# A change to a kernel

A Trainium2 kernel in raw Bass. Each change is traced through the code before it is run; then its result is given, and at the end why.

## The inputs

From the reference program:

~~~python
kernel_name = 'mk_conv_preact_d2_conv_nchw64_07db83'
~~~

The reference program's inputs, by name, type and shape:

~~~text
x: float32 [4, 64, 256, 256]
L0_conv_w_in: float32 [510, 64]
L0_conv_w_dw: float32 [170, 1, 3, 3]
L0_conv_fft_weight: float32 [170, 1, 1, 8, 5]
L0_conv_w_out: float32 [64, 170]
L1_conv_ln1_g: float32 [2, 64]
L1_conv_ln1_b: float32 [2, 64]
L1_conv_lam_re: float32 [2, 64]
L1_conv_lam_im: float32 [2, 64]
L1_conv_B_re: float32 [2, 64, 64]
L1_conv_B_im: float32 [2, 64, 64]
L1_conv_C_re: float32 [2, 64, 128]
L1_conv_C_im: float32 [2, 64, 128]
L1_conv_D: float32 [2, 64]
L1_conv_log_step: float32 [2, 64]
L1_conv_ln2_g: float32 [2, 64]
L1_conv_ln2_b: float32 [2, 64]
L1_conv_ff_enc: float32 [2, 64, 64]
L1_conv_ff_dec: float32 [2, 64, 64]
L1_conv_fusion_w: float32 [64, 128]
L1_conv_fusion_b: float32 [64]
~~~

## The kernel

This version passes the check below. Parts that the changes do not touch are left out, as marked.

~~~python
import concourse.bass as bass
from concourse import mybir
import numpy as np
F32 = mybir.dt.float32
F32R = mybir.dt.float32r
I32 = mybir.dt.int32
ALU = mybir.AluOpType
ACT = mybir.ActivationFunctionType
C, H, W, HID = 64, 256, 256, 170
PX = H * W
NS = 64
T = 8
NG = 16
HL = HID - 128
EPS = 1e-5
NT = 64
# ... lines 17 to 19 left out
NW = 8
W_CONV, W_U, W_G42, W_GATE, W_FR, NWP = 0, 640, 746, 852, 980, 1150
SEMAPHORES = (
# ... lines 23 to 30 stand in the diff
    "kD", "kC", "kTo", "fi_in0", "fi_in1", "fl_in0", "fl_in1", "fq0", "yd", "y", "gl", "x2", "cc", "sr", "w", "tw", "va", "se", "tb",
    "rsb", "bd", "n2", "scanb", "tnb", "tq", "tx", "X1", "X", "av0", "av1", "avs0", "avs1", "ah0", "ah1", "ost", "finv", "finh", "il",
)
class Chain:
    def __init__(self, e, sem):
        self.e, self.sem, self.n = e, sem, 0
# ... lines 37 to 40 left out
def constants():
    k = {}
    basis, sel = [], []
    y, x = np.meshgrid(np.arange(8), np.arange(8), indexing="ij")
    seen = set()
    for kx in range(5):
        for ky in range(8):
            if kx in (0, 4):
# ... lines 49 to 52 left out
                row = np.zeros(40)
# ... lines 54 to 56 left out
            else:
                row = np.zeros(40)
                row[ky * 5 + kx] = 1.0
                alone = False
            ph = 2 * np.pi * (ky * y + kx * x) / 8
            for f in (np.cos,) if alone else (np.cos, np.sin):
                v = f(ph).reshape(64)
                basis.append(v / np.linalg.norm(v))
                sel.append(row)
    R = np.array(basis)
# ... lines 67 to 73 stand in the diff
    k["k_ctr"] = (p[:, None] // 64 == p[None, :] // 64) * ((p[:, None] == p[None, :]) - 1.0 / 64)
    e = np.zeros((128, 4, 32))
    b = np.zeros((4, 32, 4, 4, 128))
    mask = np.zeros((4, 32, 1))
# ... lines 78 to 85 left out
    k["k_E"] = np.concatenate([e.reshape(128, 128), mask.reshape(128, 1), np.kron(np.eye(4), np.ones((32, 1)))], 1)
    k["k_Bc"] = np.concatenate([b.sum(3).reshape(128, 512), np.roll(b.sum(3), 64, 3).reshape(128, 512)], 1)
    k["k_id"] = 1.0 * (p[:, None] % 64 == np.arange(64)[None, :])
    return {n: np.ascontiguousarray(v, dtype=np.float32) for n, v in k.items()}
def build(nc, a, NB):
    offset = [(nc.sbuf_base + 31) // 32 * 32]
    def at(name, shape, dt=F32):
        n = int(np.prod(shape[1:])) * 4
        t = nc.alloc_sbuf_tensor_at(name, shape, dt, offset=offset[0])
        offset[0] += (n + 31) // 32 * 32
        assert offset[0] <= nc.sbuf_usable_end, (name, offset[0])
        return t
# ... lines 98 to 102 left out
    x1h_d = dram("x1h_d", [NB, 2, C, H, 128])
    x1v_d = dram("x1v_d", [NB, 16, 2, C, 2, 128, 8])
    fx_d = dram("fx_d", [NB, 2, NG, 128, 2048])
    fl_d = dram("fl_d", [NB, 2, NG, 128, 2048])
    acc_d = dram("acc_d", [NB, 16, 2, C, 2, 128, 8])
# ... lines 108 to 117 left out
    bias = at("bias", [128, 1])
    g1 = at("g1", [128, 2])
    gn, ga = at("gn", [128, 12]), at("ga", [128, 12])
    pm1 = at("pm1", [128, 128])
    vb, nm = gn[:, 2:3], ga[:, 3:4]
    base = offset[0]
    LW = at("LW", [128, 1819])
    base0 = offset[0]
    cv128 = LW[:, W_CONV:W_U].rearrange("p (a b) -> p a b", a=5)
    Wt, woA, wo42 = LW[:, NWP:1490], LW[:, 1490:1554], LW[0:106, 1554:1682]
    ctr, wd = LW[:, 1682:1810], LW[:, 1810:1819]
    CC = at("CC", [128, 2, 4224])
    off_p = offset[0]
# ... lines 131 to 152 left out
    wdw = at("wdw", [128, 9, HID])
    winT = at("winT", [128, 3 * HID])
    fwT = at("fwT", [40, HID])
    woT = at("woT", [HL, 64])
    sel = at("sel", [40, 128])
# ... lines 158 to 170 left out
    off_s = offset[0]
    offset[0] = off_p
    gin = [[at(f"gin{i}", [128, 2048]) for i in range(2)]]
# ... lines 174 to 190 stand in the diff
    F128 = [at(f"F128{i}", [128, 2, 512]) for i in range(2)]
    F42 = [at(f"F42{i}", [106, 512]) for i in range(2)]
    FP42 = [[at(f"FQ{i}{p}", [106, 512], F32R) for p in range(2)] for i in range(2)]
    WO = [at(f"WO{i}", [106, 128], F32R) for i in range(2)]
    xo = [at(f"xo{i}", [128, 2048]) for i in range(2)]
    x1h = [t[0:64, :].rearrange("c (p r w) -> c p r w", p=2, r=8) for t in xo]
    x1v = [t[64:128, :].rearrange("c (k p v h w) -> c k p v h w", k=16, p=2, v=2, h=4) for t in xo]
# ... lines 198 to 200 left out
    offset[0] = base
    S = [at(f"S{i}", [128, 8194]) for i in range(2)]
# ... lines 203 to 207 left out
    base1 = offset[0]
# ... lines 209 to 213 left out
    offset[0] += 2048
    off_f = offset[0]
    fx = [at(f"fx{i}", [128, 4, 512]) for i in range(2)]
    fp = [[at(f"fp{i}{p}", [128, 4, 512], F32R) for p in range(2)] for i in range(2)]
    off_t = offset[0]
    tt = at("tt", [128, 4, 512])
    Y = [at(f"Y{i}", [128, 2, 512]) for i in range(2)]
    off_e = offset[0]
    offset[0] = base1
# ... lines 223 to 229 left out
    fi, fq = fx[::-1], fp[::-1]
    assert offset[0] <= off_f
    assert offset[0] <= off_t
    offset[0] = off_t
    NW = 8
    tW = at("tW", [128, NW, 512])
    assert offset[0] >= off_e
    off_v = offset[0]
    av = [at(f"av{i}", [128, 2, 128, 8]) for i in range(2)]
# ... lines 239 to 245 stand in the diff
    def meeting(e, k, working=True):
        if working:
# ... lines 248 to 251 left out
    def setup_sp(e):
        for dst, src in [
                (sel[:], a["k_sel"]), (pm1[:], a["k_pm1"]), (C2[:], a["C2"]),
                (ctr, a["k_ctr"]), (En[:], a["k_E"]), (Bc0[:], a["k_Bc"]), (idn[:], a["k_id"]),
                (par[:], a["par"]), (Bt[:], a["Bt"]), (BB[:], a["BB"]), (Ct[:], a["Ct"]), (Dv[:], a["Dv"]),
                (wdw[:], a["wdw"]), (wd, a["wd42"]), (winT[:], a["winT"]), (fwT[:], a["fwT"]), (woT[:], a["woT"][128:HID, :]),
                (woT0[:], a["woT"][0:128, :]), (enc[:], a["enc"]), (decT[:], a["decT"]), (wfT[:], a["wfT"]),
                (fb[:], a["fb"]), (g2[:], a["g2"]), (b2[:], a["b2"]), (g1[:], a["g1"]), (b1[:], a["b1"])]:
            e.dma_start(dst, src).then_inc(sem["ld"], 16)
# ... lines 261 to 265 left out
        for i, c in enumerate((slice(0, 2048), slice(2048, 4096))):
# ... lines 267 to 272 left out
        e.wait_ge(sem["LW"], 1)
        e.wait_ge(sem["LWp"], 1)
        e.dma_start(lw_d, LW[:]).then_inc(sem["kst"], 16)
        e.wait_ge(sem["kst"], 16 * STORES)
    def setup_dve(e, own):
# ... lines 278 to 347 left out
        P = [(pw[:, i, 0, :], pw[:, i, 1, :]) for i in range(9)]
# ... lines 349 to 398 left out
        while m < 512:
            A, B = [tm[:, j, :].rearrange("p (d m) -> p d m", d=2)[:, :, 0:m] for j in range(2)]
# ... lines 401 to 487 left out
        told(e.tensor_copy(Wt[:, HID:2 * HID], ps[5][:, 0:HID]), "LW", 1)
    def setup_pool(e, own):
        def copy(o, v):
            own(e.tensor_scalar(o, v, 1.0, None, ALU.mult))
        e.wait_ge(sem["ld"], 16 * LOADS)
        e.memset(LW[:, 0:1682], 0.0).then_inc(sem["LW0"], 1)
# ... lines 494 to 497 left out
        for j, hf, tap in taps:
            own(e.tensor_tensor(cv128[hf, j, :], winT[hf, HID:HID + 128], wdw[hf, tap, 0:128], ALU.mult))
        for hf, c in ((lo, W_U), (hi, W_U + 64)):
            copy(LW[hf, c:c + HL], winT[hf, HID + 128:2 * HID])
        for hf, c in ((lo, W_G42), (hi, W_G42 + 64)):
# ... lines 503 to 518 left out
    def setup_pe(e):
        e.wait_ge(sem["ld"], 16 * LOADS)
        e.matmul(ps[5][:, 0:HID], sel[:], fwT[:], start=True, stop=True).then_inc(sem["wt"], 1)
        for dr in range(2):
# ... lines 523 to 525 left out
            for lag in range(-7, 8):
                bank, col = divmod((lag + 7) * 64, 512)
# ... lines 528 to 560 left out
    def gn1_sp(e, b, k):
        if k >= 2:
            e.wait_ge(sem["gn1b"], 16 * b + k - 1)
        for h in range(2):
            src = a["x"][b, :, 128 * h + 8 * k:128 * h + 8 * k + 8, :].rearrange("c h w -> c (h w)")
            e.dma_start(gin[b > 0][k % 2][64 * h:64 * h + 64, :], src).then_inc(sem[f"gin{k % 2}"], 16)
    def gn1_dve(e, b, t):
        k, j = divmod(t, 4)
        if j == 0:
            e.wait_ge(sem[f"gin{k % 2}"], 32 * (8 * b + k // 2 + 1))
        ins = e.bn_stats(st1[b > 0][:, t, :], gin[b > 0][k % 2][:, 512 * j:512 * j + 512])
# ... lines 572 to 596 left out
        e.wait_ge(sem["gnx"], n + 1)
    def gn_act(e, n, g):
# ... lines 599 to 604 stand in the diff
        e.wait_ge(sem[f"sth{st % 2}"], 32 * (16 * b + st // 2 + 1))
    def stv_there(e, b, st):
# ... lines 607 to 609 left out
    def load_h_rows(e, b, t):
        if t >= NT:
            return
        e.wait_ge(sem["p2"], NT * b + t + 1)
        if t >= 2:
            e.wait_ge(sem["gate42"], NT * b + t - 1)
        for p in range(2):
            e.dma_start(HH[t % 2][64 * p:64 * p + 64, :, :].bitcast(F32),
                        PP[t % 2][0:64, :, 130 * p:130 * p + 1170].bitcast(F32)).then_inc(sem[f"h{t % 2}"], 16)
    def load_raw(e, b, st):
        lo, hi = (1 if st == 0 else 0), (9 if st == 31 else 10)
# ... lines 621 to 631 stand in the diff
    def l0_sp(e, b):
        if b:
            store_rows(e, b - 1, NG - 2)
# ... lines 635 to 642 stand in the diff
            if b:
# ... lines 644 to 649 stand in the diff
            if b + 1 < NB and st % 2 == 0 and st < 30:
# ... lines 651 to 656 stand in the diff
                load_raw(e, b, st + 3)
            for p in range(2):
                e.dma_start(x1h_d[b, p, :, 8 * st:8 * st + 8, :], x1h[st % 2][:, p, :, :]).then_inc(sem[f"sth{st % 2}"], 16)
            if st == 31:
                e.wait_ge(sem["x1va"], b + 1)
                e.wait_ge(sem["x1vp"], b + 1)
            else:
                e.wait_ge(sem["x1v"], 31 * b + st + 1)
            for p in range(2):
                for v in range(2):
                    e.dma_start(x1v_d[b, :, p, :, v, 4 * st:4 * st + 4, :].rearrange("k c h w -> c k h w"),
                                x1v[st % 2][:, :, p, v, :, :]).then_inc(sem[f"stv{st % 2}"], 16)
            load_h_rows(e, b, 2 * st + 5)
        for st in (30, 31):
            sth_there(e, b, st)
# ... lines 672 to 700 stand in the diff
            m = xr[t % 2][:, :, 64 * i:64 * i + 64]
            for p in range(2):
                ins = e.matmul(ps[i][:], w(p, W_GATE, 128), m, start=(p == 0), stop=(p == 1))
            ins.then_inc(sem["gate"], 1)
        def conv(t, i, blocks):
            if t >= NT:
                return
            if blocks[0] == 0:
                if i == 0:
                    e.wait_ge(sem["p2"], NT * b + t + 1)
                if t:
                    e.wait_ge(sem["fu"], 2 * (NT * b + t - 1) + i + 1)
            col = 64 * i
            if blocks[0] == 2 or i and blocks[0] == 0:
                h_there(e, b, t)
            for j in blocks:
                if j == 4:
                    if i == 0:
                        e.wait_ge(sem["xr"], NT * b + t + 1)
                    m = xr[t % 2][:, :, 64 * i:64 * i + 64]
                    for p in range(2):
                        e.matmul(ps[2 + i][:], w(p, W_CONV + 512, 128), m, start=False, stop=False)
                    continue
                for pw_, px in PARTS:
                    u, v = P[t % 2][px], Hh[t % 2][px]
                    m = (u[:, 0:8, col:col + 64], u[:, 2:10, col + 1:col + 65], v[:, 0:8, col + 2:col + 66],
                         v[:, 1:9, col:col + 64])[j]
                    e.matmul(ps[2 + i][:], w(pw_, W_CONV + 128 * j, 128), m,
                             start=(j == 0 and pw_ == 0 and px == 0), stop=False)
        def pointwise(t, k):
# ... lines 731 to 734 left out
            if t:
                if k < 2:
                    e.wait_ge(sem["ge"], 2 * (NT * b + t - 1) + k + 1)
                else:
                    e.wait_ge(sem["ge42"], NT * b + t)
# ... lines 740 to 742 left out
            ins.then_inc(sem["um"], 1)
        def gate42(t):
            e.wait_ge(sem["uc"], 3 * (NT * b + t) + 3)
            for pw_, px in PARTS:
                ins = e.matmul(ps[5][0:106, :], w(pw_, W_G42, 106), Hh[t % 2][px][:, 1:8:2, 1:129],
                               start=(pw_ == 0 and px == 0), stop=(pw_ == 1))
# ... lines 749 to 772 stand in the diff
            if t < 0:
                return
# ... lines 775 to 851 stand in the diff
                e.wait_ge(sem["fu"], 2 * (NT * b + t - 2) + i + 1)
            e.activation(G[t % 2][:, i, :], ps[i][:], ACT.Gelu).then_inc(sem["ge"], 1)
        def ge42(t):
            e.wait_ge(sem["gate42"], NT * b + t + 1)
            if t >= 2:
                e.wait_ge(sem["fu42"], NT * b + t - 1)
            e.activation(G42[t % 2][:], ps[5][0:106, :], ACT.Gelu).then_inc(sem["ge42"], 1)
        def fh42(t):
            if t < 0:
                return
            e.wait_ge(sem["fu42"], NT * b + t + 1)
            if t >= 2:
                e.wait_ge(sem["wout"], NT * b + t - 1)
            e.activation(FP42[t % 2][0][:], F42[t % 2][:], ACT.Copy).then_inc(sem["fh42"], 1)
        def uc(t, k):
            if t >= NT:
                return
            e.wait_ge(sem["um"], 3 * (NT * b + t) + k + 1)
            if t >= 2 and k == 0:
                e.wait_ge(sem["tap"], 9 * (NT * b + t - 1))
            e.activation(U[t % 2][:, 3 * k:3 * k + 3, :].rearrange("c r w -> c (r w)"), ps[(0, 1, 5)[k]][0:106, 0:390],
                         ACT.Copy).then_inc(sem["uc"], 1)
        def columns(st):
            e.wait_ge(sem["x1"], NT * b + 2 * st + 2)
            if st >= 2:
                stv_there(e, b, st - 2)
            for ph in range(2):
                for pw_ in range(2):
# ... lines 880 to 903 stand in the diff
                ins = e.activation(xr[t % 2][hf], src, ACT.Copy)
            ins.then_inc(sem["xr"], 1)
        if not b:
            wp1(e, b)
# ... lines 908 to 942 stand in the diff
        stv_there(e, b, 29)
        for ph, pw_ in ((0, 0), (0, 1), (1, 0)):
            dst, src = to_columns(31, ph, pw_)
            ins = e.activation(dst, src, ACT.Copy)
        ins.then_inc(sem["x1va"], 1)
    def to_columns(st, ph, pw_):
        return (x1v[st % 2][:, :, ph, pw_, :, :].rearrange("c k h w -> c h k w"),
                x1h[st % 2][:, pw_, :, :].rearrange("c (h p) (k w) -> c p h k w", p=2, w=8)[:, ph])
    def l0_pool(e, own, b):
        if not b:
            pads(e, own, b)
        e.wait_ge(sem["x1"], NT * (b + 1))
        stv_there(e, b, 29)
        dst, src = to_columns(31, 1, 1)
        e.tensor_scalar(dst, src, 1.0, None, ALU.mult).then_inc(sem["x1vp"], 1)
    def pads(e, own, b):
        mean = ga[:, 8:9]
# ... lines 960 to 963 left out
        for i in range(3):
            for hf, c in ((slice(0, 64), 0), (slice(0, 64), 257), (slice(64, 128), 256), (slice(64, 128), 257)):
                own(e.tensor_scalar(raw[i][hf, :, c], mean[hf].to_broadcast([64, 10]), 1.0, None, ALU.mult))
            if i == 0:
                e.tensor_scalar(raw[0][:, 0, :], mean.to_broadcast([128, 258]), 1.0, None, ALU.mult).then_inc(sem["pad"], 1)
        e.drain().then_inc(sem["pad"], 1)
    def wp1(e, b):
        if b:
            e.wait_ge(sem["lw"], 16 * b)
# ... lines 973 to 983 stand in the diff
            return
        st, dt = divmod(t, 2)
        if dt == 0:
            raw_here(e, b, st)
        if t in (0, 2):
            e.wait_ge(sem["pad"], 2 * b + 1 + t // 2)
        if t == 62:
            e.wait_ge(sem["pad31"], b + 1)
        if t >= 2:
            e.wait_ge(sem["gate42"], NT * b + t - 1)
            h_there(e, b, t - 2)
        e.activation(P[t % 2][0][:], raw[st % 3][:, :, 128 * dt:128 * dt + 130], ACT.Identity, bias=nm).then_inc(sem["p1"], 1)
    def l0_dve(e, own, b):
        def p2(t):
            if t >= NT:
                return
            st, dt = divmod(t, 2)
# ... lines 1001 to 1015 stand in the diff
            if t >= 2 and i == 0:
                e.wait_ge(sem["wout"], NT * b + t - 1)
            e.tensor_tensor(F128[t % 2][:, i, :], ps[2 + i][:], G[t % 2][:, i, :], ALU.mult).then_inc(sem["fu"], 1)
        def depthwise(t, taps):
            if t >= NT:
                return
            o = F42[t % 2][:].rearrange("c (a w) -> c a w", a=4)
            for i in taps:
                y, x = divmod(i, 3)
                u = U[t % 2][:, y:y + 7:2, x:x + 128]
                if i == 0:
                    e.wait_ge(sem["uc"], 3 * (NT * b + t) + 3)
                    ins = e.tensor_scalar(o, u, wd[0:106, 0:1], None, ALU.mult)
                else:
                    e.wait_ge(sem["tap"], 9 * (NT * b + t) + i)
                    ins = e.scalar_tensor_tensor(o, u, wd[0:106, i:i + 1], o, ALU.mult, ALU.add)
                ins.then_inc(sem["tap"], 1)
# ... lines 1033 to 1039 stand in the diff
        def fl42(t):
            if t < 0:
                return
            e.wait_ge(sem["fh42"], NT * b + t + 1)
            if t >= 2:
                e.wait_ge(sem["wout"], NT * b + t - 1)
            e.tensor_tensor(FP42[t % 2][1][:], F42[t % 2][:], FP42[t % 2][0][:].bitcast(F32),
                            ALU.subtract).then_inc(sem["fl42"], 1)
        def x1(t):
            if t < 0:
                return
            st, dt = divmod(t, 2)
            e.wait_ge(sem["wout"], NT * b + t + 1)
            if b and t == 0:
                e.wait_ge(sem["finh"], M * b)
            if st >= 2 and dt == 0:
                sth_there(e, b, st - 2)
# ... lines 1057 to 1063 stand in the diff
        def bn(t):
            st, dt = divmod(t, 2)
            if not dt:
# ... lines 1067 to 1069 left out
            e.wait_ge(sem["x1"], NT * b + 2 * st + 2)
            v = x1h[st % 2][:].rearrange("c p r w -> c (p r w)")
            for j in (0, 1) if dt else (2, 3):
                ins = e.bn_stats(st2[:, 4 * st + j, :], v[:, 512 * j:512 * j + 512])
            if t == NT:
                ins.then_inc(sem["bn2"], 1)
# ... lines 1076 to 1093 stand in the diff
            if t == 60:
# ... lines 1095 to 1101 stand in the diff
                fl42(t)
            if b + 1 < NB and t >= 2:
# ... lines 1104 to 1107 left out
        x1(NT - 1)
# ... lines 1109 to 1118 left out
        if b + 1 < NB:
            gn_aggr(e, 2 * b + 2, 128, st1[1], ga, 16 * (b + 2))
# ... lines 1121 to 1123 left out
    def load_x(e, b, d, g):
# ... lines 1125 to 1127 left out
        for p in range(2):
            for odd in range(2):
                src = (x1v_d[b, g, p ^ odd].rearrange("c v (o h) w -> c v o (h w)", o=2) if d else
                       x1h_d[b, p ^ odd, :, 16 * g:16 * g + 16, :].rearrange("c (v o h) w -> c v o (h w)", v=2, o=2))
                dst = xin[g % 2][64 * p:64 * p + 64, :].rearrange("c (v o k) -> c v o k", v=2, o=2)
                e.dma_start(dst[:, :, odd], src[:, :, odd]).then_inc(sem[f"xin{g % 2}"], 16)
# ... lines 1134 to 1184 left out
    def deviations_b(e, own, f, n, done, value, out):
# ... lines 1186 to 1191 left out
        e.tensor_tensor(RD[:].rearrange("k (q c) -> k q c", q=4), rs[:].unsqueeze(1).to_broadcast([128, 4, 128]),
                        own_q.unsqueeze(2).to_broadcast([128, 4, 128]), ALU.mult).then_inc(sem[out], 1)
# ... lines 1194 to 1284 left out
    def pa_act(e, b, d):
        f = phase(b, d)
        def xcsq(g, i):
# ... lines 1288 to 1297 left out
            e.activation(u, x, ACT.Square, bias=vb).then_inc(sem["sq0"], 1)
            if g >= 2:
                e.wait_ge(sem["nn"], M * f + n - 7)
            e.activation(v, x, ACT.Identity, bias=vb).then_inc(sem["sq"], 1)
        def round_(g, i):
# ... lines 1303 to 1308 left out
            e.activation(piece(fp[g % 2][0], i, d), piece(fx[g % 2], i, d), ACT.Copy).then_inc(sem["f1"], 1)
        def blocks(g):
            if g < 0:
                return
            e.wait_ge(sem["rs"], NG * f + g + 1)
            if g:
                e.wait_ge(sem["bc"], M * f + 4 * g)
            for q in range(4):
                ins = e.activation(RD[:, 128 * q:128 * q + 128], rs[:], ACT.Identity, scale=own_q[:, q:q + 1])
            ins.then_inc(sem["rd"], 1)
        e.wait_ge(sem["vb"], b + 1)
        for g in range(NG + 1):
# ... lines 1321 to 1327 left out
            if g < NG:
# ... lines 1329 to 1331 left out
                e.activation(rs[:], ps[2][:, 0:128], ACT.Sqrt, bias=eps[:]).then_inc(sem["sd"], 1)
# ... lines 1333 to 1415 left out
    def pa_pool(e, b, d):
        f = phase(b, d)
        for g in range(NG):
            if g:
                turn_pool(e, f, g - 1, slice(0, 64), 512 * g + 1, d)
# ... lines 1421 to 1448 left out
    def pb_sp(e, b, d):
        f = phase(b, d)
        def load(n):
# ... lines 1452 to 1455 left out
            e.dma_start(fi[n % 2][:].rearrange("p a b -> p (a b)"), fx_d[b, d, order[n]]).then_inc(sem[f"fi_in{n % 2}"], 16)
        def load_v(n):
            if n >= 2:
                e.wait_ge(sem[f"avs{n % 2}"], 16 * (8 * b + (n - 2) // 2 + 1))
            for p, hf in ((0, slice(64, 128)), (1, slice(0, 64))):
                e.dma_start(av[n % 2][hf].rearrange("c v h w -> c (v h w)"),
                            x1v_d[b, order[n], p].rearrange("c v h w -> c (v h w)")).then_inc(sem[f"av{n % 2}"], 16)
        def load_h(n):
            g = order[n]
            for p in range(2):
                if n >= 2:
                    e.wait_ge(sem["il"], M * b + 4 * (n - 2) + 2 * p + 2)
                for v, hf in ((0, slice(64, 128)), (1, slice(0, 64))):
# ... lines 1469 to 1484 left out
        for n in range(NG + 1 if d else NG + 2):
            if 2 <= n + 2 < NG:
                load(n + 2)
            if n == NG - 1:
                if d:
                    ahead_a(e, b, 0)
                elif b + 1 < NB:
                    ahead_0(e, b + 1)
# ... lines 1493 to 1498 left out
                    load_v(n + 1)
            if not d and n >= 2:
# ... lines 1501 to 1507 stand in the diff
                elif n == NG:
                    for t in range(3):
                        load_h_rows(e, b + 1, t)
# ... lines 1511 to 1532 left out
    def fin_v(e, b, m):
        n, s = divmod(m, 4)
# ... lines 1535 to 1540 left out
    def fin_h(e, b, m):
        n, s = divmod(m, 4)
# ... lines 1543 to 1550 left out
    def interleave(e, b, n, i):
        p, v = divmod(i, 2)
# ... lines 1553 to 1556 left out
        hf = slice(64, 128) if v == 0 else slice(0, 64)
        x = ah[n % 2][hf, p, :].rearrange("c (k h w) -> c h k w", k=16, h=8)
        y = oh[64 * p:64 * p + 64].rearrange("c h (k w v) -> c v h k w", k=16, v=2)[:, v]
        e.activation(y, x, ACT.Identity, bias=bias[hf]).then_inc(sem["il"], 1)
    def pb_pe(e, b, d):
# ... lines 1562 to 1564 left out
        def first(m):
            n, s = divmod(m, 4)
# ... lines 1567 to 1582 left out
        def second(m):
            n, s = divmod(m, 4)
# ... lines 1585 to 1635 left out
    def pb_act(e, b, d):
        f = phase(b, d)
        def part(n, s):
# ... lines 1639 to 1642 left out
            e.activation(fq[n % 2][0][:, s, :], fi[n % 2][:, s, :], ACT.Copy).then_inc(sem["fq0"], 1)
        for m in range(M + 2 if d else M + 9):
            n, s = divmod(m, 4)
            if s == 1 and 1 <= n <= NG:
# ... lines 1647 to 1649 left out
                e.activation(rs[:], ps[4][:, 0:128], ACT.Sqrt, bias=eps[:]).then_inc(sem["se"], 1)
# ... lines 1651 to 1662 left out
            if 1 <= m <= M:
# ... lines 1664 to 1666 left out
                e.activation(sr[:, (m - 1) % 4, :], ps[2][:], ACT.Square, bias=cC[:, d:d + 1]).then_inc(sem["sr"], 1)
# ... lines 1668 to 1756 left out
    def vector(e):
# ... lines 1758 to 1761 left out
        gn_dve(e, own, 0, 128, ga, ps[0], ps[1])
# ... lines 1763 to 1768 left out
    def scalar(e):
# ... lines 1770 to 1772 left out
        gn_act(e, 0, ga)
# ... lines 1774 to 1780 left out
    def tensor(e):
# ... lines 1782 to 1784 left out
        gn_pe(e, 0, 128, ga, ps[0], ps[1])
# ... lines 1786 to 1820 left out
def layout(x, L0_conv_w_in, L0_conv_w_dw, L0_conv_fft_weight, L0_conv_w_out, L1_conv_ln1_g, L1_conv_ln1_b,
# ... lines 1822 to 1824 left out
    cat, A = np.concatenate, np.asarray
    def lanes(v):
        return cat([A(v).T, A(v).T], 0)
    def both(v):
        v = A(v)
        return cat([np.tile(v.reshape(1, 128), (128, 1)), lanes(v)], 1)
# ... lines 1831 to 1836 stand in the diff
    bb = pair(L1_conv_B_re, L1_conv_B_im, (1, 0, 2))
    m["BB"] = cat([bb, bb], 0)
    ct = pair(L1_conv_C_re, L1_conv_C_im, (2, 0, 1))
    m["Ct"] = ct
    m["C2"] = cat([np.stack([ct[0:64, :, j], ct[64:128, :, j]], 2) for j in range(2)], 0)
    m["Dv"], m["g1"], m["b1"] = lanes(L1_conv_D), lanes(L1_conv_ln1_g), lanes(L1_conv_ln1_b)
    m["g2"], m["b2"] = lanes(L1_conv_ln2_g), lanes(L1_conv_ln2_b)
    m["wdw"] = np.tile(A(L0_conv_w_dw).reshape(HID, 9).T[None], (128, 1, 1))
    wd = A(L0_conv_w_dw).reshape(HID, 9)[128:HID]
    gap = np.zeros((64 - HL, 9), wd.dtype)
    m["wd42"] = cat([wd, gap, wd, gap], 0)
    m["winT"] = cat([A(L0_conv_w_in).T] * 2, 0)
    m["fwT"] = A(L0_conv_fft_weight).reshape(HID, 40).T
    m["woT"] = A(L0_conv_w_out).T
    m["enc"] = A(L1_conv_ff_enc).transpose(1, 0, 2)
    m["decT"] = A(L1_conv_ff_dec).transpose(2, 0, 1)
    m["wfT"] = A(L1_conv_fusion_w).reshape(64, 2, 64).transpose(2, 1, 0)
    m["fb"] = np.tile(A(L1_conv_fusion_b).reshape(64, 1), (2, 1))
    m.update(constants())
    return {n: np.ascontiguousarray(v) for n, v in m.items()}
def kernel(**inputs):
# ... lines 1858 to 1863 left out
    a["out"] = nc.dram_tensor("out", [NB, C, H, W], F32, kind="ExternalOutput").ap()
    build(nc, a, NB)
    return run_bass_kernel_spmd(nc, [arrays], core_ids=[0]).results[0]["out"]
~~~

## The check

Each version is built for the chip and then run in the instruction-level simulator with its race detector on. The run must end, and the outputs must be finite and agree with the reference within bounds. A version can fail by a data race, a semaphore race, a deadlock, NaN or inf, wrong values, a read of memory that it has not written, or a refusal by the build. The simulator fills memory that was never written with NaN and refuses most reads of bytes that still belong to an earlier tile.

## Change 1, to the kernel above

~~~diff
--- before.py
+++ after.py
@@ -23,8 +23,8 @@
     "ld", "chain_dve", "chain_pool", "eps", "angle", "sine", "BP", "tab", "TB", "parts", "wt", "lags", "gall", "e1", "E1",
     "wu", "Wbd", "wwc", "biasp", "cB", "cBp", "cD", "cDp", "LW0", "LWp", "LW", "kst", "met",
     "gin0", "gin1", "gn1b", "gnm", "gnM", "gnv", "gnV", "gne", "gnS", "gnx",
-    "lw", "rt", "raw0", "raw1", "raw2", "sth0", "sth1", "stv0", "stv1", "pad", "pad31", "wp0", "wp", "p1", "p2", "h0", "h1", "um", "uc", "tap", "ad", "xb",
-    "xr", "xs", "xf", "fs", "z", "gate", "ge", "gate42", "ge42", "fi", "fi42", "fu", "fu42", "fh42", "fl42", "wout", "x1", "x1v", "x1va", "x1vp",
+    "lw", "rt", "raw0", "raw1", "raw2", "sth0", "sth1", "stv0", "stv1", "pad", "pad31", "wp0", "wp", "p1", "p2", "h0", "h1", "um", "uc", "tap", "ad", "xt0", "xt1", "xt2",
+    "xr", "fa", "xh", "xs", "z", "gate", "ge", "gate42", "ge42", "fi", "fi42", "fu", "fu42", "fh42", "fl42", "wout", "x1", "x1v", "x1va", "x1vp",
     "bn2", "Mb", "vbp", "vb",
     "xin0", "xin1", "kB", "kTi", "ctr", "sq0", "sq", "var", "sd", "rs", "rd", "bc", "nn", "f1", "f2", "bm", "t", "badd", "baddd",
     "scan", "tn", "fxs0", "fxs1", "fls0", "fls1", "yl0", "yl1",
@@ -67,7 +67,10 @@
     Rb = np.kron(np.eye(2), R)
     k["k_R42"] = Rb.reshape(128, 2, 4, 2, 8).transpose(0, 3, 2, 1, 4).reshape(128, 128)
     k["k_Rblk"] = np.concatenate([R, R], 0)
-    k["k_Rfwd"] = Rb.T
+    Rt = np.concatenate([R, R], 0).reshape(2, 64, 64).transpose(0, 2, 1).reshape(128, 64).copy()
+    Rt[:, 0] = 1.0 / 64
+    k["k_Rfwd"] = Rt
+    sel[0] = 8.0 * sel[0]
     k["k_sel"] = np.concatenate([np.array(sel), np.array(sel)], 0).T
     p = np.arange(128)
     k["k_pm1"] = 0.25 * ((p[:, None] % 64) // 2 == (p[None, :] % 64) // 2)
@@ -174,17 +177,23 @@
     st1 = [at("st1", [128, 64, 6])]
     assert offset[0] <= off_p + 2 * 4224 * 8
     offset[0] = base0
-    Rblk, R42, Rfwd = at("Rblk", [128, 64]), at("R42", [128, 128]), at("Rfwd", [128, 128])
-    WP = [at(f"WP{i}", [128, NWP], F32R) for i in range(2)]
+    off_r = base0 + 10496
+    Rblk, R42, Rfwd = at("Rblk", [128, 64]), at("R42", [128, 128]), at("Rfwd", [128, 64])
+    WP = [at(f"WP{i}", [128, W_FR], F32R) for i in range(2)]
+    FR = at("FR", [128, HID])
+    assert offset[0] <= off_r
+    offset[0] = off_r
     raw = [at(f"raw{i}", [128, 10, 258]) for i in range(3)]
     PP = [at(f"P{i}", [128, 2, 1300], F32R) for i in range(2)]
     HH = [at(f"H{i}", [128, 2, 1170], F32R) for i in range(2)]
     P = [[t[:, p, :].rearrange("c (r w) -> c r w", w=130) for p in range(2)] for t in PP]
     Hh = [[t[:, p, :].rearrange("c (r w) -> c r w", w=130) for p in range(2)] for t in HH]
     U = [at(f"U{i}", [106, 9, 130]) for i in range(2)]
-    xb = [at(f"xb{i}", [128, 1024], F32R) for i in range(2)]
+    off_x = offset[0]
+    xh = [at(f"xh{i}", [128, 4, 2, 64]) for i in range(2)]
+    offset[0] = off_x + 8192
     xr = [at(f"xr{i}", [128, 8, 128], F32R) for i in range(2)]
-    XF = [at(f"XF{i}", [128, 2 * HID]) for i in range(2)]
+    offset[0] += 2752
     Z = [at(f"Z{i}", [128, 8, HID]) for i in range(2)]
     G = [at(f"G{i}", [128, 2, 512]) for i in range(2)]
     G42 = [at(f"G42{i}", [106, 512]) for i in range(2)]
@@ -239,7 +248,10 @@
     offset[0] = off_v
     ah = [at(f"ah{i}", [128, 2, 1024]) for i in range(2)]
     oh = at("oh", [128, 8, 256])
-    ps = [nc.alloc_psum_tensor(f"ps{i}", [128, 512], F32) for i in range(8)]
+    XT = [at(f"XT{i}", [128, 512]) for i in range(3)]
+    ps = [nc.alloc_psum_tensor(f"ps{i}", [128, 512], F32) for i in range(6)]
+    ps67 = nc.alloc_psum_tensor("ps6", [128, 2, 512], F32)
+    ps += [ps67[:, i, :] for i in range(2)]
     sem = {n: nc.alloc_semaphore(f"s_{n}") for n in SEMAPHORES}
     def phase(b, d):
         return 2 * b + 1 - d
@@ -599,6 +611,7 @@
         e.wait_ge(sem["gne"], n + 1)
         e.activation(g[:, 10:11], g[:, 9:10], ACT.Sqrt).then_inc(sem["gnS"], 1)
     RAWS = (11, 11, 10)
+    XTS = (22, 21, 21)
     def raw_here(e, b, st):
         e.wait_ge(sem[f"raw{st % 3}"], 32 * (RAWS[st % 3] * b + st // 3 + 1))
     def sth_there(e, b, st):
@@ -621,11 +634,22 @@
         for h in range(2):
             e.dma_start(raw[st % 3][64 * h:64 * h + 64, lo:hi, 1 - h:257 - h],
                         a["x"][b, :, 8 * st - 1 + lo:8 * st - 1 + hi, :]).then_inc(sem[f"raw{st % 3}"], 16)
+    def load_xt(e, b, t):
+        if t >= NT:
+            return
+        if t >= 3:
+            e.wait_ge(sem["fa"], NT * b + t - 2)
+        elif b:
+            e.wait_ge(sem["fa"], NT * b)
+        e.dma_start(XT[t % 3][:], a["xT"][b, t]).then_inc(sem[f"xt{t % 3}"], 16)
+    def xt_there(e, b, t):
+        e.wait_ge(sem[f"xt{t % 3}"], 16 * (XTS[t % 3] * b + t // 3 + 1))
     def ahead_0(e, b):
         if b:
             e.wait_ge(sem["X"], 16 * phase(b - 1, 0) + NG)
             e.dma_start(LW[:], lw_d).then_inc(sem["lw"], 16)
         load_raw(e, b, 0)
+        load_xt(e, b, 0)
         e.dma_start(Rfwd[:], a["k_Rfwd"]).then_inc(sem["rt"], 16)
         e.dma_start(Rblk[:], a["k_Rblk"]).then_inc(sem["rt"], 16)
         e.dma_start(R42[:], a["k_R42"]).then_inc(sem["rt"], 16)
@@ -635,8 +659,10 @@
         else:
             ahead_0(e, b)
             load_h_rows(e, b, 0)
+            load_xt(e, b, 1)
             load_raw(e, b, 1)
             load_h_rows(e, b, 1)
+            load_xt(e, b, 2)
             load_raw(e, b, 2)
             load_h_rows(e, b, 2)
         if b + 1 < NB:
@@ -644,6 +670,8 @@
                 e.wait_ge(sem["finh"], M * b)
             gn1_sp(e, b + 1, 0)
         load_h_rows(e, b, 3)
+        for t in (3, 4, 5):
+            load_xt(e, b, t)
         for st in range(32):
             if b and st == 1:
                 store_rows(e, b - 1, NG - 1)
@@ -651,6 +679,8 @@
                 gn1_sp(e, b + 1, st // 2 + 1)
             e.wait_ge(sem["x1"], NT * b + 2 * st + 2)
             load_h_rows(e, b, 2 * st + 4)
+            load_xt(e, b, 2 * st + 6)
+            load_xt(e, b, 2 * st + 7)
             if st + 3 < 32:
                 e.wait_ge(sem["p2"], NT * b + 2 * st + 2)
                 e.wait_ge(sem["p1"], NT * b + 2 * st + 2)
@@ -672,29 +702,40 @@
             stv_there(e, b, st)
         e.wait_ge(sem["fi42"], NT * (b + 1))
         ahead_a(e, b, 1)
+    def slot(k):
+        p, j = divmod(k, 2)
+        return 4 * (p // 2) + 2 * j + p % 2
     def l0_pe(e, b):
         def w(part, c, n):
             return WP[part][:, c:c + n]
-        def xs(t, c):
+        def forward(t):
             if t >= NT:
                 return
-            n = 4 * t + c
-            if c == 0:
-                e.wait_ge(sem["xb"], NT * b + t + 1)
-            if n:
-                e.wait_ge(sem["z"], 4 * NT * b + n)
-            for j in range(2):
-                k = 128 * (2 * c + j)
-                for p in range(2):
-                    ins = e.matmul(ps[6][:, HID * j:HID * j + HID], xb[t % 2][:, k:k + 128], w(p, W_FR, HID),
-                                   start=(p == 0), stop=(p == 1))
+            xt_there(e, b, t)
+            if t:
+                e.wait_ge(sem["z"], 2 * (NT * b + t) - (2 if t > 1 else 0))
+            for k in range(8):
+                p, j = divmod(k, 2)
+                for i in range(2):
+                    hf = slice(64 * i, 64 * i + 64)
+                    ins = e.matmul(ps[6 + i][64 * j:64 * j + 64, 64 * p:64 * p + 64], XT[t % 3][hf, 64 * k:64 * k + 64],
+                                   Rfwd[hf, :], start=True, stop=True, skip_group_check=True)
+            ins.then_inc(sem["fa"], 1)
+        def point(t, h):
+            if t >= NT:
+                return
+            if h:
+                e.wait_ge(sem["z"], 2 * (NT * b + t) + 1)
+            else:
+                e.wait_ge(sem["xh"], NT * b + min(t + 2, NT) if t else NT * b + 1)
+            for p in range(2):
+                for j in range(2):
+                    hf = slice(64 * j, 64 * j + 64)
+                    for i in range(2):
+                        ins = e.matmul(ps[6 + j][64 * i:64 * i + 64, HID * p:HID * p + HID],
+                                       xh[t % 2][hf, 2 * h + p, i, :], FR[hf, :], start=True, stop=True,
+                                       skip_group_check=True)
             ins.then_inc(sem["xs"], 1)
-        def fs(t, c):
-            if t >= NT:
-                return
-            n = 4 * t + c
-            e.wait_ge(sem["xf"], 4 * NT * b + n + 1)
-            e.matmul(ps[6][:, 0:2 * HID], Rfwd[:], XF[n % 2][:], start=True, stop=True).then_inc(sem["fs"], 1)
         def gate(t, i):
             e.wait_ge(sem["uc"], 3 * (NT * b + t) + i + 1)
             e.wait_ge(sem["xr"], NT * b + t + 1)
@@ -749,24 +790,25 @@
             ins.then_inc(sem["gate42"], 1)
         def finv(t):
             for k in range(8):
-                if k % 2 == 0:
-                    e.wait_ge(sem["z"], 4 * (NT * b + t) + k // 2 + 1)
+                if k % 4 == 0:
+                    e.wait_ge(sem["z"], 2 * (NT * b + t) + k // 4 + 1)
                 for i in range(2):
                     hf = slice(64 * i, 64 * i + 64)
                     o = ps[2 + i][:].rearrange("p (r k c) -> p r k c", r=8, k=8)[:, :, k, :]
                     for q in (slice(0, 64), slice(64, 128)):
-                        ins = e.matmul(o[q], Z[t % 2][hf, k, q], Rblk[hf, :], start=False, stop=(k == 7))
+                        ins = e.matmul(o[q], Z[t % 2][hf, slot(k), q], Rblk[hf, :], start=False, stop=(k == 7))
                     if k == 7:
                         ins.then_inc(sem["fi"], 1)
         def finv42(t):
-            e.wait_ge(sem["z"], 4 * (NT * b + t) + 4)
-            if t:
-                e.wait_ge(sem["ad"], NT * b + t)
+            o42 = ps[4 if t < NT - 1 else 6]
+            e.wait_ge(sem["z"], 2 * (NT * b + t) + 2)
+            if t and t < NT - 1:
+                e.wait_ge(sem["x1"], NT * b + t)
             R = R42[:].rearrange("k (p a i w) -> k p a i w", p=2, a=4, i=2)
             for k in range(8):
                 for p in range(2):
-                    o = ps[4][64 * p:64 * p + HL, :].rearrange("p (a i k w) -> p k a i w", a=4, i=2, k=8)
-                    ins = e.matmul(o[:, k], Z[t % 2][:, k, 128:HID], R[:, p], start=True,
+                    o = o42[64 * p:64 * p + HL, :].rearrange("p (a i k w) -> p k a i w", a=4, i=2, k=8)
+                    ins = e.matmul(o[:, k], Z[t % 2][:, slot(k), 128:HID], R[:, p], start=True,
                                    stop=True, skip_group_check=True)
             ins.then_inc(sem["fi42"], 1)
         def wout(t):
@@ -775,77 +817,70 @@
             e.wait_ge(sem["fu"], 2 * (NT * b + t) + 2)
             if t:
                 e.wait_ge(sem["x1"], NT * b + t)
+            if t < NT - 1:
+                e.wait_ge(sem["ad"], NT * b + t + 1)
             s = t % 2
             m = F128[s][:].rearrange("c i (a q w) -> c q a i w", q=2, w=64)
             for p in range(2):
-                e.matmul(ps[7][64 * p:64 * p + 64, :], woA, m[:, p], start=True, stop=False, skip_group_check=True)
+                e.matmul(ps[4][64 * p:64 * p + 64, :], woA, m[:, p], start=True, stop=False, skip_group_check=True)
             e.wait_ge(sem["fl42"], NT * b + t + 1)
             for w, x in PARTS:
-                ins = e.matmul(ps[7][:], WO[w][:], FP42[s][x][:], start=False, stop=(w == 1), skip_group_check=True)
+                ins = e.matmul(ps[4][:], WO[w][:], FP42[s][x][:], start=False, stop=(w == 1), skip_group_check=True)
             ins.then_inc(sem["wout"], 1)
         e.wait_ge(sem["wp"], b + 1)
         e.wait_ge(sem["rt"], 48 * (b + 1))
         if b:
             e.wait_ge(sem["n2"], M * (phase(b - 1, 0) + 1))
-        xs(0, 0)
+        forward(0)
         conv(0, 0, range(2))
         conv(0, 1, range(2))
         for k in range(3):
             pointwise(0, k)
         e.matmul(ps[4][0:106, :], w(0, W_U, 106), HH[0][:, 0, 0:512], start=True, stop=True)
-        fs(0, 0)
+        point(0, 0)
         conv(0, 0, range(2, 5))
-        xs(0, 1)
         conv(0, 1, range(2, 3))
-        fs(0, 1)
+        point(0, 1)
         conv(0, 1, range(3, 5))
-        xs(0, 2)
         gate(0, 0)
         gate(0, 1)
-        fs(0, 2)
+        forward(1)
         gate42(0)
-        xs(0, 3)
-        fs(0, 3)
         for t in range(NT):
             if t:
                 gate(t, 0)
                 gate(t, 1)
                 conv(t, 0, range(2, 5))
-            xs(t + 1, 0)
+            forward(t + 2)
             if t:
-                conv(t, 1, range(3))
-            fs(t + 1, 0)
-            if t:
-                conv(t, 1, range(3, 5))
+                conv(t, 1, range(5))
             finv(t)
-            xs(t + 1, 1)
+            point(t + 1, 0)
             if t:
                 gate42(t)
-            fs(t + 1, 1)
             pointwise(t + 1, 0)
             pointwise(t + 1, 1)
-            xs(t + 1, 2)
             if t == NT - 1:
                 finv42(t)
             wout(t - 1)
-            fs(t + 1, 2)
             pointwise(t + 1, 2)
             conv(t + 1, 0, range(1))
-            xs(t + 1, 3)
+            point(t + 1, 1)
             if t < NT - 1:
                 finv42(t)
             conv(t + 1, 0, range(1, 2))
-            fs(t + 1, 3)
         wout(NT - 1)
     def l0_act(e, b):
-        def xf(t, c):
+        def coefficients(t):
             if t >= NT:
                 return
-            n = 4 * t + c
-            e.wait_ge(sem["xs"], 4 * NT * b + n + 1)
-            if n >= 2:
-                e.wait_ge(sem["fs"], 4 * NT * b + n - 1)
-            e.activation(XF[n % 2][:], ps[6][:, 0:2 * HID], ACT.Copy).then_inc(sem["xf"], 1)
+            e.wait_ge(sem["fa"], NT * b + t + 1)
+            if t >= 2:
+                e.wait_ge(sem["xs"], 2 * (NT * b + t - 1))
+            v = xh[t % 2][:].rearrange("c p i k -> c i p k")
+            u = ps67[:, :, 0:256].rearrange("c i (p k) -> c i p k", p=4)
+            e.activation(v[:, :, :, 1:64], u[:, :, :, 1:64], ACT.Copy)
+            e.activation(v[:, :, :, 0:1], u[:, :, :, 0:1], ACT.Identity, bias=nm).then_inc(sem["xh"], 1)
         def ge(t, i):
             e.wait_ge(sem["gate"], 2 * (NT * b + t) + i + 1)
             if t >= 2:
@@ -880,24 +915,13 @@
                     dst, src = to_columns(st, ph, pw_)
                     ins = e.activation(dst, src, ACT.Copy)
             ins.then_inc(sem["x1v"], 1)
-        def blocks(t):
+        def rows(t):
             if t >= NT:
                 return
             e.wait_ge(sem["p1"], NT * b + t + 1)
             e.wait_ge(sem["p2"], NT * b + t + 1)
             if t >= 2:
                 e.wait_ge(sem["fi"], 2 * (NT * b + t - 2) + 2)
-            for p in range(2):
-                hf = slice(64 * p, 64 * p + 64)
-                for i in range(2):
-                    c = 64 * i + 1 - p
-                    dst = xb[t % 2][hf, :].rearrange("c (k i r w) -> c i r k w", k=8, i=2, r=8)[:, i]
-                    src = P[t % 2][p][hf, 1:9, c:c + 64].rearrange("c r (k w) -> c r k w", w=8).bitcast(F32)
-                    ins = e.activation(dst, src, ACT.Copy)
-            ins.then_inc(sem["xb"], 1)
-        def rows(t):
-            if t >= NT:
-                return
             for p in range(2):
                 hf = slice(64 * p, 64 * p + 64)
                 src = P[t % 2][p][hf, 1:9, 1 - p:129 - p].bitcast(F32)
@@ -908,35 +932,28 @@
             p1(e, b, 0)
         else:
             e.wait_ge(sem["n2"], M * (phase(b - 1, 0) + 1))
-        blocks(0)
+        coefficients(0)
         rows(0)
         p1(e, b, 1)
-        xf(0, 0)
         for k in range(3):
             uc(0, k)
-        blocks(1)
         rows(1)
-        for c in range(1, 4):
-            xf(0, c)
+        coefficients(1)
         for t in range(NT):
             ge(t, 0)
             ge(t, 1)
-            xf(t + 1, 0)
             fh42(t - 1)
+            coefficients(t + 2)
             if b and t in (0, 1, 2, 4):
                 for i in (0, 1) if t in (0, 2) else (2, 3):
                     interleave(e, b - 1, NG - 2 + (t >= 2), i)
             if t >= 3 and t % 2:
                 columns((t - 3) // 2)
-            xf(t + 1, 1)
             ge42(t)
             uc(t + 1, 0)
             uc(t + 1, 1)
-            xf(t + 1, 2)
             p1(e, b, t + 2)
             uc(t + 1, 2)
-            xf(t + 1, 3)
-            blocks(t + 2)
             rows(t + 2)
         fh42(NT - 1)
         e.wait_ge(sem["x1"], NT * (b + 1))
@@ -973,11 +990,12 @@
         else:
             e.wait_ge(sem["gnx"], 1)
         e.activation(WO[0][:], wo42, ACT.Copy)
-        e.activation(WP[0][:], LW[:, 0:NWP], ACT.Identity, scale=ga[:, 0:1]).then_inc(sem["wp0"], 1)
+        e.activation(FR[:], LW[:, W_FR:NWP], ACT.Identity, scale=ga[:, 0:1])
+        e.activation(WP[0][:], LW[:, 0:W_FR], ACT.Identity, scale=ga[:, 0:1]).then_inc(sem["wp0"], 1)
     def wp2(e, b):
         e.wait_ge(sem["wp0"], b + 1)
         e.tensor_tensor(WO[1][:], wo42, WO[0][:].bitcast(F32), ALU.subtract)
-        e.scalar_tensor_tensor(WP[1][:], LW[:, 0:NWP], ga[:, 0:1], WP[0][:].bitcast(F32), ALU.mult,
+        e.scalar_tensor_tensor(WP[1][:], LW[:, 0:W_FR], ga[:, 0:1], WP[0][:].bitcast(F32), ALU.mult,
                                ALU.subtract).then_inc(sem["wp"], 1)
     def p1(e, b, t):
         if t >= NT:
@@ -1001,15 +1019,14 @@
             e.wait_ge(sem["p1"], NT * b + t + 1)
             e.scalar_tensor_tensor(P[t % 2][1][:], raw[st % 3][:, :, 128 * dt:128 * dt + 130], nm,
                                    P[t % 2][0][:].bitcast(F32), ALU.add, ALU.subtract).then_inc(sem["p2"], 1)
-        def z(t, c):
+        def z(t, h):
             if t >= NT:
                 return
-            n = 4 * t + c
-            e.wait_ge(sem["fs"], 4 * NT * b + n + 1)
-            if t >= 2 and c == 0:
+            e.wait_ge(sem["xs"], 2 * (NT * b + t) + h + 1)
+            if t >= 2 and h == 0:
                 e.wait_ge(sem["fi42"], NT * b + t - 1)
-            e.tensor_tensor(Z[t % 2][:, 2 * c:2 * c + 2, :].rearrange("p a b -> p (a b)"),
-                            ps[6][:, 0:2 * HID], Wt, ALU.mult).then_inc(sem["z"], 1)
+            e.tensor_tensor(Z[t % 2][:, 4 * h:4 * h + 4, :].rearrange("q (j p) h -> q j (p h)", j=2), ps67[:, :, 0:2 * HID],
+                            Wt.unsqueeze(1).to_broadcast([128, 2, 2 * HID]), ALU.mult).then_inc(sem["z"], 1)
         def fu(t, i):
             e.wait_ge(sem["fi"], 2 * (NT * b + t) + i + 1)
             e.wait_ge(sem["ge"], 2 * (NT * b + t) + i + 1)
@@ -1033,7 +1050,7 @@
         def fu42(t):
             e.wait_ge(sem["fi42"], NT * b + t + 1)
             e.wait_ge(sem["tap"], 9 * (NT * b + t + 1))
-            e.tensor_tensor(F42[t % 2][:], ps[4][0:106, :], F42[t % 2][:], ALU.add).then_inc(sem["ad"], 1)
+            e.tensor_tensor(F42[t % 2][:], ps[4 if t < NT - 1 else 6][0:106, :], F42[t % 2][:], ALU.add).then_inc(sem["ad"], 1)
             e.wait_ge(sem["ad"], NT * b + t + 1)
             e.wait_ge(sem["ge42"], NT * b + t + 1)
             e.tensor_tensor(F42[t % 2][:], F42[t % 2][:], G42[t % 2][:], ALU.mult).then_inc(sem["fu42"], 1)
@@ -1057,7 +1074,7 @@
                 e.wait_ge(sem["x1v"], 31 * b + st - 1)
             for p in range(2):
                 o = x1h[st % 2].rearrange("c p (a q) w -> c q p a w", q=2)[:, p, :, :, 64 * dt:64 * dt + 64]
-                u = ps[7][64 * p:64 * p + 64, :].rearrange("c (a w p) -> c p a w", a=4, p=2)
+                u = ps[4][64 * p:64 * p + 64, :].rearrange("c (a w p) -> c p a w", a=4, p=2)
                 r = raw[st % 3][0:64, 1 + p:8 + p:2, 128 * dt + 1:128 * dt + 129].rearrange("c r (w p) -> c p r w", p=2)
                 ins = e.tensor_tensor(o, u, r, ALU.add)
             ins.then_inc(sem["x1"], 1)
@@ -1076,18 +1093,16 @@
         wp2(e, b)
         for t in range(2):
             p2(t)
-        for c in range(4):
-            z(0, c)
+        for h in range(2):
+            z(0, h)
         depthwise(0, range(4))
         for t in range(NT):
-            z(t + 1, 0)
             depthwise(t, range(4, 7))
             fu(t, 0)
             fu(t, 1)
-            z(t + 1, 1)
+            z(t + 1, 0)
             fl42(t - 1)
             depthwise(t, range(7, 9))
-            z(t + 1, 2)
             if t == NT - 1:
                 fu42(t)
             x1(t - 1)
@@ -1095,7 +1110,7 @@
                 e.tensor_copy(raw[1][:, 9, :], ga[:, 8:9].to_broadcast([128, 258])).then_inc(sem["pad31"], 1)
                 e.wait_ge(sem["pad31"], b + 1)
             p2(t + 2)
-            z(t + 1, 3)
+            z(t + 1, 1)
             if t < NT - 1:
                 fu42(t)
             else:
@@ -1501,7 +1516,9 @@
                 if n < NG:
                     load_h(n)
                 if n == NG - 1 and b + 1 < NB:
+                    load_xt(e, b + 1, 1)
                     load_raw(e, b + 1, 1)
+                    load_xt(e, b + 1, 2)
                     load_raw(e, b + 1, 2)
                 if n < NG or b + 1 == NB:
                     store_rows(e, b, n - 2)
@@ -1831,6 +1848,7 @@
     def pair(re, im, perm):
         return np.stack([A(re).transpose(perm), A(im).transpose(perm)], 2)
     m = {"x": A(x)}
+    m["xT"] = A(x).reshape(-1, C, 32, 8, 2, 2, 8, 8).transpose(0, 2, 4, 5, 3, 7, 6, 1).reshape(-1, NT, 128, 512)
     m["par"] = np.stack([both(L1_conv_lam_re), both(L1_conv_lam_im), both(L1_conv_log_step)], 1)
     bt = pair(L1_conv_B_re, L1_conv_B_im, (2, 0, 1))
     m["Bt"] = cat([bt, bt], 0)
~~~

### Trace

1. The diff, in order.
- Semaphores: `xb`, `xf`, `fs` go; `xt0..2`, `fa`, `xh` come.
- Constants: `k_Rfwd` becomes [128,64] with column 0 at 1/64; `sel[0]` is scaled by 8.
- SBUF: `Rfwd` and `WP` shrink, `FR` is new, `xh` replaces `xb`, `XF` becomes a gap, and `XT` (3 × 2048 B) follows `oh`.
- PSUM: banks 6 and 7 become `ps67`.
- SP: `load_xt` and its calls in `ahead_0`, `l0_sp` and `pb_sp`; `xt_there` is called by `forward` on PE.
- PE: `forward` and `point` replace `xs` and `fs`; `finv` uses `slot`; `finv42` and `wout` share bank 4, the last `finv42` using bank 6.
- ACT: `coefficients` replaces `xf` and `blocks`; `wp1` writes `FR`.
- DVE: `z` runs twice a tile; `fu42` and `x1` change bank.
- Host: `m["xT"]`.

2. Constants. Row 0 of R is kx=ky=0 with value 1/8 everywhere, so its coefficient is 8 × the patch mean. Column 1/64 yields the mean, `nm` is added as bias, and `8.0 * sel[0]` restores the factor in `Wt`. The other basis rows sum to zero, so the mean does not touch them. The scaling precedes `k["k_sel"]`, so it takes effect.

3. SBUF. The old head was 256+512+512+2·4608 = 10496, which matches `off_r`. The new one is 256+512+256+2·3936+704 = 9600, within the assertion. `xh` takes 4096 of the 8192 kept for `xb`; 2·1376 = 2752 matches the `XF` gap. `av` ends 16384 bytes past `off_v`, and `XT` starts 24576 past it, clear of both `av` and `oh`. The full total needs omitted lines.

4. Shapes. `xT` is transposed to (st, dt, i, r, w, k, C): partition 64i+8r+w, column 64k+c, fitting `XT[t % 3][hf, 64 * k:64 * k + 64]`. `forward` writes bank 6+i, partitions 64j, columns 64p. `coefficients` reads that as c i p k into `xh`. `point` puts patch 2(2h+p)+j in bank 6+j at column 170p. `z` stores it at slot 4h+2j+p, and `slot(2(2h+p)+j)` gives the same. The row tile by half goes to a separate bank in both matmul sets, as the Trainium skill's PSUM page asks of different row tiles. `z` has one PSUM input, which is legal on VectorE.

5. `FR`: `wp1` writes it before the `WP[0]` instruction that increments `wp0`; `wp2` waits for that and increments `wp`, and PE waits for `wp`. ScalarE is strict FIFO in the Trainium skill's PSUM page. Closed.

6. Bank 4: `finv42(t)` waits `x1` ≥ t, hence x1(t-1) has read wout(t-1). `wout(t)` waits `ad` ≥ t+1, hence `fu42(t)` has read finv42(t). At t=63, `finv42(63)` goes to bank 6 after `z` reaches 128, while `wout(62)` keeps bank 4. That rotation holds.

7. Banks 6/7: is each `forward` ordered behind the previous `coefficients` read? For t=3, `point(1,0)` earlier on PE waited `xh` ≥ 3, so coefficients(2) had finished, and `z` ≥ 4 covers z(1). For t=2, the wait is `z` ≥ 2·2−2 = 2, namely z(0). `point(0,0)` waited only `xh` ≥ 1. Between `forward(1)` and `forward(2)` PE runs just `gate42(0)`, waiting `uc` ≥ 3, and ACT issues those uc before `coefficients(1)`. XT(2) is loaded without a wait on `xh`. Thus forward(2) writes the columns coefficients(1) reads, with no wait between them. Whether they overlap in time depends on four-odd gate matmuls against two activations. This is an open race.

8. XT counts: 64 tiles over 3 slots give 22, 21, 21, as `XTS` says. `forward(3)` needs `xt0` ≥ 16·2 = 32 for b=0, which requires load_xt(0) and load_xt(3).

9. Does SP reach load_xt(3) in time? SP's order for b=0 is XT0, h0, XT1, raw1, h1, XT2, raw2, `load_h_rows(e, b, 2)`, possibly gn1, `load_h_rows(e, b, 3)`, and only then `for t in (3, 4, 5): load_xt(e, b, t)`. The h2 load waits `p2` ≥ 3 and `gate42` ≥ 1; gate42(0) needs only forward(1), and p2(2) in DVE loop 0 comes after z(1,0), which needs forward(2) with XT2. Those are available, so SP proceeds to h3.

10. `load_h_rows(3)` waits `p2` ≥ 4 and `gate42` ≥ 2. The second increment of `gate42` is gate42(1), in PE loop trip t=1. There PE runs `gate(1,0)`, `gate(1,1)`, `conv(1, 0, range(2, 5))`, then `forward(t + 2)` = forward(3), then conv, finv, `point(2,0)`, and only then `gate42(1)`. Forward(3) blocks at `xt0` ≥ 32 until load_xt(3), which sits behind SP's wait for gate42(1).

11. Is there another way round? `load_xt` for t=3 is called only from that SP loop; `ahead_0` loads t=0, and l0_sp and pb_sp load 1 and 2 early. `gate42` is incremented only in `gate42`, once per t. The other wait closes the same ring: p2(3) is in DVE trip t=1 after `z(2,0)`, which needs `point(2,0)`, behind forward(3) on PE. So SP waits on PE and DVE, and both wait on SP. No timing avoids it.

12. Steady trips, for comparison: at st=0 SP loads XT6 and XT7 after h4; h4 waits gate42 ≥ 3, which needs forward(4), loaded by then. At st=1, `x1` ≥ 4 needs forward(6), loaded at st=0. At the end load_xt(64) returns. The ring is confined to the prologue.

13. Weighing. The ring of step 10 is met in the first image, tile 1, on every schedule. The race of step 7 comes a little earlier in program order, but whether the accesses meet depends on timing or on how strictly the detector orders them. The forecast is that the run stops with SP at h row load 3 and PE at forward(3); a reported race on banks 6/7 is the second possibility.

Verdict before the run: it deadlocks (chance of passing: 3 in 100).

### Result

The version failed with a data race.

~~~text
PsumBankConflict: PSUM bank conflict (core 0): Activation READ(ps6) and the earlier PE WRITE(ps6) both use PSUM bank 6, partitions 0-31, and nothing orders them: the earlier instruction is PE instruction #225 and engine Activation is only synchronized with PE instructions through #217.
Prior Instruction I-53154 :  PE Matmult out=[dt.float32@ps6_set+64:[[1024, 64], [1, 64]]] in=[dt.float32@Rfwd_110_set:[[64, 64], [1, 64]], dt.float32@XT2_188_set+128:[[512, 64], [1, 64]]] start_tensor_calc=True stop_tensor_calc=True tile_size=(64, 64) tile_position=(0, 0) 
Current Instruction I-32426 : ACT Activation wait:S[s_fa]>=2 out=[dt.float32@xh1_124_set+1:[[512, 128], [64, 2], [128, 4], [1, 63]]] in=[dt.float32@ps6_set+1:[[1024, 128], [512, 2], [64, 4], [1, 63]], 0, 1, 0] func=ActivationFunctionType.Copy 
~~~

## Trying a fix

Step 7 found this race: PE instruction #225 is a `forward(2)` matmul from `XT2`, the Activation read behind `s_fa` >= 2 is `coefficients(1)`, and #217 bounds its known PE order. `forward` needs `xh`. The ring of step 10 is the next fault, so the XT3 to XT5 loads move too.

~~~diff
--- before.py
+++ after.py
@@ -656,4 +656,6 @@
     def l0_sp(e, b):
         if b:
+            for t in (3, 4, 5):
+                load_xt(e, b, t)
             store_rows(e, b - 1, NG - 2)
         else:
@@ -666,4 +668,6 @@
             load_raw(e, b, 2)
             load_h_rows(e, b, 2)
+            for t in (3, 4, 5):
+                load_xt(e, b, t)
         if b + 1 < NB:
             if b:
@@ -671,6 +675,4 @@
             gn1_sp(e, b + 1, 0)
         load_h_rows(e, b, 3)
-        for t in (3, 4, 5):
-            load_xt(e, b, t)
         for st in range(32):
             if b and st == 1:
@@ -715,4 +717,5 @@
             if t:
                 e.wait_ge(sem["z"], 2 * (NT * b + t) - (2 if t > 1 else 0))
+                e.wait_ge(sem["xh"], NT * b + t)
             for k in range(8):
                 p, j = divmod(k, 2)
~~~

`forward(t)` now follows `coefficients(t - 1)`, which does not need `forward(t)`. The moved loads need only `fa` up to 3 per image, reached before h row 3; for a later image they also precede a store that likely waits for `interleave` behind `coefficients(3)`. Counts and space stay. The main risk is the last `fu42`: it reads bank 6 in partitions 42 to 63 and columns 340 to 511, which no printed line writes. A pass is likelier than not. Chance of passing: 77 in 100.

The patched version read memory that it had not written, or went out of bounds.

~~~text
RuntimeError: Attempt to read data for psum tensor ps6 (id: 7) accessed memory that's partially uninitialized
~~~

### A second try, on top of the first

The first race is gone and no deadlock is reported; a fault it hid now shows. The message names `ps6` but no instruction. `fu42(63)` reads all 512 columns of bank 6 in partitions 0 to 105. There `forward` fills columns 0 to 255, `point` 0 to 339, and `finv42(63)` only partitions 0 to 41 and 64 to 105. So partitions 42 to 63, columns 340 to 511, have no printed writer. Bank 4 has one, the 106-row matmul before `point(0, 0)`. The change's `o42` line moved the last tile to bank 6 without it. The gap rows need finite values, since `fu42` reads them and `wout` multiplies them. A copy of that matmul goes into `finv42` after its `z` wait, when the last `z` has read the bank, and before the real rows are written.

~~~diff
--- before.py
+++ after.py
@@ -806,4 +806,6 @@
             o42 = ps[4 if t < NT - 1 else 6]
             e.wait_ge(sem["z"], 2 * (NT * b + t) + 2)
+            if t == NT - 1:
+                e.matmul(o42[0:106, :], w(0, W_U, 106), HH[0][:, 0, 0:512], start=True, stop=True)
             if t and t < NT - 1:
                 e.wait_ge(sem["x1"], NT * b + t)
~~~

All 106 rows of bank 6 hold finite data before `fu42(63)`, and `finv42` then overwrites the rows that count with `start=True`. The `z` count of 128 per image puts the last `z` read first, and `point(63, 0)` already waited for the last `coefficients`. `HH[0]` keeps tile 62, and SP moves on only after `fi42`. No count or space changes. What remains is a hidden fault in later phases or in the values; a pass is likely. Chance of passing: 84 in 100.

The patched version passed the check.

The passing run differs from the failing run before it by the extra bank 6 matmul alone, so it bears that matmul out. The `xh` wait and the moved loads were only run together, and the version was not run on a chip. The patch cures what was reported. The wait is needed at t=2; elsewhere `point` already gives it. Loading before `store_rows` rests on that function's left-out wait. In later images SP reaches that store only after `fa` has reached 3.

## Why change 1 failed

A quadrant of a PSUM bank that one engine reads may be written again by another engine only when the write is ordered after the last read, and every element that an instruction such as `fu42` reads must have been written. Before the change each `xs` after an image's first awaited the previous `z`, and the last `finv42` stayed in bank 4.

The Trainium skill's PSUM page says TensorE writing and ScalarE reading one bank and quadrant together raises `PSUM_COLLISION` and spoils the read. A write that finishes first also replaces tile 1's data. A chip would be exposed to both; not run.

The trace in hindsight. Step 13 went wrong. Step 7 had found the exact pair, yet step 13 put it second because "whether the accesses meet depends on timing". The check fails any data race, and the ground the message gives is that "nothing orders them", not that the two accesses met in time. PE also reaches `forward(2)` before the `forward(3)` where step 10 has it block, so the race comes first.

Step 7's finding, "This is an open race", holds. Its remark that overlap depends on "four-odd gate matmuls against two activations" was the weak part: the missing wait alone decides.

The ring of steps 9 to 11 stands in the code. It was not run, since the race stopped the failing version and the first try moved the loads together with the new wait. The patched version does not have it: for the first image tiles 3 to 5 are loaded before `load_h_rows(e, b, 3)`.

Step 6 passed the last `finv42` in bank 6 on order alone: "That rotation holds". The order does, but it did not ask whether all that `fu42` reads there had been written. The first try's run stopped on a partly unwritten `ps6`, and the run passed once the patched version wrote all 106 rows first.

To carry over. When a software pipeline reuses a PSUM bank, check the prologue trips separately for a wait on the previous reader. If both accesses of an unordered pair are reached before a certain deadlock stops their engines, expect the race report first. When a result moves to another bank, check that everything its reader takes in has been written there, gap rows included.
